# A change to a kernel

A Trainium2 kernel in raw Bass. Each change is traced through the code before it is run; then its result is given, and at the end why.

## The inputs

From the reference program:

~~~python
kernel_name = 'mk_hybrid_d1_jaxref_r8_3cb341'
~~~

The reference program's inputs, by name, type and shape:

~~~text
L0_attn_a_x: float32 [2, 1024, 128]
L0_attn_a_W_q: float32 [1024, 128]
L0_attn_a_W_k: float32 [1024, 128]
L0_attn_a_W_v: float32 [1024, 128]
L0_attn_a_W_o: float32 [128, 1024]
L0_attn_b_W_Iq: float32 [128, 128]
L0_attn_b_W_Ik: float32 [128, 128]
L0_attn_b_W_Iw: float32 [4, 128]
L0_attn_b_gate_bias: float32 [4]
L0_attn_b_head_importance_bias: float32 [16]
L0_attn_b_W_q: float32 [128, 128]
L0_attn_b_W_k: float32 [128, 128]
L0_attn_b_W_v: float32 [128, 128]
L0_attn_b_W_gv: float32 [128, 128]
L0_attn_b_W_go: float32 [128, 128]
L0_attn_b_W_o: float32 [128, 128]
L0_ffn_router_w: float32 [8, 128]
L0_ffn_W1: float32 [8, 128, 512]
L0_ffn_b1: float32 [8, 512]
L0_ffn_W2: float32 [8, 512, 128]
L0_ffn_b2: float32 [8, 128]
~~~

## The kernel

This version passes the check below. Parts that the changes do not touch are left out, as marked.

~~~python
from contextlib import ExitStack
import concourse.bass as bass
import numpy as np
from concourse import mybir
F32 = mybir.dt.float32
BF16 = mybir.dt.bfloat16
I32 = mybir.dt.int32
ALU = mybir.AluOpType
ACT = mybir.ActivationFunctionType
AX_X = mybir.AxisListType.X
P = 128
BATCH, SEQ, D = 2, 1024, 128
TOKENS = BATCH * SEQ
TILES = TOKENS // P
QT = SEQ // P
GROUPS = TILES // 4
# ... lines 17 to 19 left out
HEADS, HD = 16, 8
IDX_HEADS, D_IDX = 4, 32
HPI = HEADS // IDX_HEADS
# ... lines 23 to 25 left out
PAIRS = BATCH * IDX_HEADS
SPLITS = 6
Q_PART = [0, 1, 2, 0, 1, 0]
K_PART = [0, 0, 0, 1, 1, 2]
M_ROWS = 2
STACK = M_ROWS + SPLITS * HD
VW = HD + 1
MASKED = -1.0e30
TAKEN = -3.0e38
FUTURE = -2.0e38
FLOOR = -1.0e38
# ... lines 37 to 42 stand in the diff
EREST = CAP - EROWS
ORDER = [0, 2, 4, 6, 7, 5, 3, 1]
UNITS = [(hi, qt) for hi in range(IDX_HEADS) for qt in ORDER]
# ... lines 46 to 63 left out
EGROUPS = [(0, 512 * g, [P] * 4) for g in range(4)] + [
    (e, TOKENS + (e - 1) * CAP, [P, P, EREST]) for e in range(1, EXPERTS)]
EGROUPS = EGROUPS[4:] + EGROUPS[:4]
ETILE = []
_n = 0
for _g in EGROUPS:
# ... lines 70 to 75 stand in the diff
        self.index, self.engine, self.nth, self.count = {}, [], [], {"act": 0, "dve": 0}
    def add(self, key, engine):
        self.index[key] = len(self.engine)
        self.engine.append(engine)
        self.count[engine] += 1
        self.nth.append(self.count[engine])
    def fill(self, pe, key):
        n = self.index[key]
        if n >= 8:
            pe.wait_ge(self.freed[self.engine[n - 8]], self.nth[n - 8])
        return n % 8
    def read(self, engine, key):
        n = self.index[key]
        engine.wait_ge(self.ready, n + 1)
        return n % 8
def hybrid_block(nc, x, Wq_a, Wk_a, Wv_a, Wo_a, W_Iq, W_Ik, gate_bias, W_q, W_k, W_v, W_gv, W_go, W_o,
                 router_w, W1, b1, W2, b2, rope_cos, rope_sin, out):
    with ExitStack() as ctx:
        def sb(name, shape, dt=F32):
            return ctx.enter_context(nc.sbuf_tensor(name, shape, dt))
        def sem(name):
            return ctx.enter_context(nc.semaphore(name))
        def dram(name, shape, dt=F32):
            return nc.dram_tensor(name, shape, dt, kind="Internal").ap()
        PS = ctx.enter_context(nc.psum_tensor("PS", [P, 8, 512], F32))
        ident = sb("ident", [P, P])
# ... lines 102 to 108 stand in the diff
        X = sb("X", [P, TILES, D])
        XN = sb("XN", [P, TILES, D])
        XNT = sb("XNT", [P, TOKENS])
        stats = sb("stats", [P, TILES, 6])
        meanvar = sb("meanvar", [P, TILES, 2])
        std = sb("std", [P, TILES])
        rstd = sb("rstd", [P, TILES])
        eps = sb("eps", [P, 1])
        big = sb("big", [P, 3, 2048])
        wbT = sb("wbT", [P, 8, P])
        wswT = sb("wswT", [P, 2, P])
        rw = sb("rw", [EXPERTS, P])
        rwT = sb("rwT", [P, EXPERTS])
        b1r = sb("b1r", [EXPERTS * FC, P])
        b1T = sb("b1T", [P, EXPERTS * FC])
        b2r = sb("b2r", [1, EXPERTS * D])
        gbr = sb("gbr", [1, PAIRS])
        neg_gb = sb("neg_gb", [P, PAIRS])
# ... lines 127 to 130 left out
        arena = sb("arena", [P, 15360])
        wa = [arena[:, 1024 * i:1024 * (i + 1)].rearrange("p (c d) -> p c d", d=P) for i in range(4)]
        wb = arena[:, 4096:5120].rearrange("p (c d) -> p c d", d=P)
        wo_t = arena[:, 5120:6144].rearrange("p (c d) -> p c d", d=P)
        XG = arena[:, 0:GTILES * D].rearrange("p (j d) -> p j d", d=D)
# ... lines 136 to 142 stand in the diff
        BIAS = [arena[:, 7168 + 512 * i:7168 + 512 * (i + 1)].bitcast(BF16) for i in range(4)]
        KS = [arena[:, 9216 + 1024 * i:9216 + 1024 * (i + 1)].bitcast(BF16)
              .rearrange("p (a n) -> p a n", a=2) for i in range(2)]
        QSw = [arena[:, 11264 + 2048 * i:11264 + 2048 * (i + 1)] for i in range(2)]
        QS = [v.bitcast(BF16).rearrange("p (a b n) -> p a b n", a=2, b=2) for v in QSw]
# ... lines 148 to 152 left out
        VALL = sb("VALL", [P, PAIRS, QT, HPI, VW])
        OALL = XNT[:, :].rearrange("p (n t c) -> p n t c", n=PAIRS, t=QT)
        GO = big[:, 0, :].rearrange("p (t d) -> p t d", d=D)
# ... lines 156 to 164 stand in the diff
        mh = [sb(f"mh{i}", [P, 2, P], BF16) for i in range(2)]
        rden = sb("rden", [P, HPI])
        lg = sb("lg", [P, TILES, EXPERTS])
        r8a = sb("r8a", [P, TILES, EXPERTS])
        r8b = sb("r8b", [P, TILES, EXPERTS])
        ex = sb("ex", [P, TILES, EXPERTS])
# ... lines 171 to 177 stand in the diff
        pos = sb("pos", [P, TILES], I32)
        XS = dram("XS", [SLOTS, D])
# ... lines 180 to 183 left out
        wa_loaded = [sem(f"wa_loaded{i}") for i in range(4)]
        small_loaded = sem("small_loaded")
        experts_loaded = sem("experts_loaded")
        consts_set = sem("consts_set")
# ... lines 188 to 190 left out
        ps_ready = sem("ps_ready")
        act_freed, dve_freed = sem("act_freed"), sem("dve_freed")
        var_ready, std_ready, xn_ready, xnT_ready = sem("var_ready"), sem("std_ready"), sem("xn_ready"), sem("xnT_ready")
        dve_step = sem("dve_step")
        prepared = sem("prepared")
# ... lines 196 to 208 stand in the diff
        staged_qkv = [sem(f"staged_qkv{s}") for s in range(2)]
        ld_ready, expk_ready, nexp_ready, key_ready, top_step, bias_ready = (
            sem("ld_ready"), sem("expk_ready"), sem("nexp_ready"), sem("key_ready"), sem("top_step"), sem("bias_ready"))
        mx_ready, mx_read, mh_ready, mt_ready, mrow_ready = (
            sem("mx_ready"), sem("mx_read"), sem("mh_ready"), sem("mt_ready"), sem("mrow_ready"))
        key_step, bias_step, mx_step = sem("key_step"), sem("bias_step"), sem("mx_step")
        st_ready, prob_ready, pv_step, ot_ready, ft_ready, fin_step, o_ready = (
            sem("st_ready"), sem("prob_ready"), sem("pv_step"), sem("ot_ready"), sem("ft_ready"), sem("fin_step"), sem("o_ready"))
        o_stored = sem("o_stored")
        LOOP_SEMS = [ld_ready, expk_ready, nexp_ready, key_ready, top_step, bias_ready, mx_ready, mx_read, mh_ready,
                     mt_ready, mrow_ready, key_step, bias_step, mx_step, st_ready, prob_ready, pv_step, ot_ready, ft_ready,
                     fin_step, o_ready, o_stored]
# ... lines 221 to 227 stand in the diff
            for g in range(GROUPS):
                bk.add(("xT", k, g), "act")
# ... lines 230 to 232 left out
        def plan_ffn(f):
            bk.add(("logits", f), "dve")
# ... lines 235 to 240 stand in the diff
                for c in range(FC):
                    bk.add(("h", f, g, c), "act" if c % 2 else "dve")
# ... lines 243 to 246 left out
        for b in range(BATCH):
            bk.add(("G", b), "act")
            for i in range(4):
# ... lines 250 to 267 stand in the diff
        plan_residual(1)
        plan_xt(4)
        plan_ffn(1)
# ... lines 271 to 311 stand in the diff
            sp.dma_start(b1r[:, :], b1.rearrange("e (c p) -> (e c) p", p=P)).then_inc(small_loaded, 16)
            sp.dma_start(b2r[:, :], b2.rearrange("(a e) d -> a (e d)", a=1)).then_inc(small_loaded, 16)
# ... lines 314 to 322 stand in the diff
            whole = SLOTS // P
            sp.dma_start(XS[0:whole * P, :].rearrange("(p j) d -> p (j d)", p=P),
                         arena[:, 8192:8192 + whole * D]).then_inc(slots_zeroed, 16)
            sp.dma_start(XS[whole * P:SLOTS, :], arena[0:SLOTS - whole * P, 8192:8192 + D]).then_inc(slots_zeroed, 16)
# ... lines 327 to 345 left out
            sp.dma_start(rcos, rope_cos).then_inc(rope_loaded, 16)
            sp.dma_start(rsin, rope_sin).then_inc(rope_loaded, 16)
            for o in range(2):
                sp.wait_ge(idx_ready, GROUPS * (o + 1))
# ... lines 350 to 378 stand in the diff
                                 ).then_inc(o_stored, 16)
                sp.wait_ge(o_stored, 16 * IDX_HEADS)
                sp.wait_ge(iter_done, 4 * it + 4)
                sp.sem_inc(iter_seen, 1)
# ... lines 383 to 395 left out
        def _(pool):
            steps = [0]
            def step(ins):
                steps[0] += 1
                ins.then_inc(pool_step, 1)
# ... lines 401 to 406 stand in the diff
                           allow_small_or_imprecise_dtypes=True))
            for e in range(EXPERTS):
                step(pool.memset(pow16[:, e:e + 1], float(16 ** e)))
                step(pool.memset(slot_base[:, e:e + 1], float(TOKENS + (e - 1) * CAP if e else 0)))
# ... lines 411 to 418 stand in the diff
                step(pool.tensor_copy(ident4_b[:, h, :], ident[:, :]))
            settle()
            pool.sem_inc(consts_set, 1)
            pool.memset(arena[:, 8192:8192 + SLOTS // P * D], 0.0).then_inc(arena_zeroed, 1)
# ... lines 423 to 426 left out
            pool.sem_inc(consts_set, 1)
# ... lines 428 to 435 stand in the diff
                pool.wait_ge(scattered, 16 * TILES * (f + 1))
# ... lines 437 to 445 left out
            for s in range(2):
                step(pool.memset(KS[s][0:M_ROWS, :, :], 1.0))
# ... lines 448 to 453 stand in the diff
                    w = P * (qt + 1)
# ... lines 455 to 461 left out
                    pool.affine_select(out=kv[:, w - P:w], in_=kv[:, w - P:w], pattern=[[-1, P]], compare_op=ALU.is_ge,
                                       fill=FUTURE, base=0, channel_multiplier=1).then_inc(key_step, 1)
# ... lines 464 to 487 left out
                pool.sem_inc(iter_done, 1)
                pool.wait_ge(iter_go, it + 1)
                pool.sem_inc(iter_seen, 1)
# ... lines 491 to 518 stand in the diff
            for j, name in enumerate(("AT", "C")):
# ... lines 520 to 537 stand in the diff
                for i in range(4):
                    k = bk.read(act, ("U", b, i))
                    if b == 1 and i == 0:
                        act.wait_ge(ps_ready, bk.index[("M", 0)] + 1)
# ... lines 542 to 547 stand in the diff
                if f == 0:
# ... lines 549 to 552 left out
                for g, (e, s0, rows) in enumerate(EGROUPS):
                    n = sum(rows)
                    for c in range(1, FC, 2):
# ... lines 556 to 558 left out
                        act.activation(H[g % 2][:, c, 0:n], PS[:, k, 0:n], ACT.Relu,
                                       bias=b1T[:, FC * e + c:FC * e + c + 1]).then_inc(act_freed, 1)
# ... lines 561 to 565 left out
                    if rows[-1] < P:
                        act.copy(XG[0:rows[-1], j + full, :], y[0:rows[-1], full, :]).then_inc(h_ready, 1)
                    h_count[0] += 1 + (rows[-1] < P)
                    act.wait_ge(h_ready, h_count[0])
# ... lines 570 to 575 stand in the diff
            for o in range(2):
                for c in range(GROUPS):
                    k = bk.read(act, ("idx", o, c))
# ... lines 579 to 591 stand in the diff
                    hi, qt = UNITS[j]
# ... lines 593 to 639 left out
                act.wait_ge(ft_ready, NU)
# ... lines 641 to 647 stand in the diff
        def _(pe):
# ... lines 649 to 664 stand in the diff
                for a in range(4):
                    ins = pe.transpose(PS[:, k, P * a:P * a + P], wa[3][:, 4 * i + a, :], ident[:, :])
                ins.then_inc(ps_ready, 1)
# ... lines 668 to 715 left out
            def ffn(f, k_ln):
# ... lines 717 to 725 left out
                for g in range(GROUPS):
                    k = bk.fill(pe, ("keyrow", f, g))
                    for a in range(4):
# ... lines 729 to 734 stand in the diff
                    e, s0, rows = EGROUPS[g]
# ... lines 736 to 741 left out
                for g, (e, s0, rows) in enumerate(EGROUPS):
# ... lines 743 to 752 left out
                    for a, r in enumerate(rows):
                        y = PS[0:r, k, D * a:D * a + D]
                        mm(y, ones[0:1, 0:r], b2r[:, D * e:D * e + D], True, False)
# ... lines 756 to 761 stand in the diff
            for o in range(2):
                for c in range(GROUPS):
# ... lines 764 to 777 stand in the diff
            mm(PS[:, 6, 0:P], mh[0][:, 0, :], mh[0][:, 1, :])
            with pe.Fori(0, BATCH) as it:
                def loads(hi):
                    return 2 * it + (hi // 2 + 1)
                def indexer(j):
                    hi, qt = UNITS[j]
# ... lines 784 to 884 left out
        def _(dve):
            steps = [0]
            def step(ins):
                steps[0] += 1
                ins.then_inc(dve_step, 1)
            def settle():
                dve.wait_ge(dve_step, steps[0])
            def do(ins):
                step(ins)
                settle()
# ... lines 895 to 915 left out
            def over_tiles(v):
                return v.unsqueeze(1).to_broadcast([P, TILES, EXPERTS])
            def over_experts(v):
                return v.unsqueeze(2).to_broadcast([P, TILES, EXPERTS])
            def pick(dst, table):
                do(dve.tensor_tensor(r8b[:, :, :], og[:, 0, :, :], table, ALU.mult))
                do(dve.tensor_reduce(dst, r8b[:, :, :], AX_X, ALU.add))
            def ffn(f):
# ... lines 924 to 938 left out
                dve.sem_inc(onehot_ready, 1)
                pick(pw, over_tiles(pow16[:, :]))
                do(dve.tensor_tensor(skey[:, :], prob, pw, ALU.mult))
                dve.sem_inc(skey_ready, 1)
# ... lines 943 to 967 stand in the diff
                for e in range(2, EXPERTS):
# ... lines 969 to 979 stand in the diff
                        n = sum(rows)
# ... lines 981 to 991 left out
                for g in range(GROUPS):
                    xs = X[:, 4 * g:4 * g + 4, :]
                    ins = dve.tensor_tensor(xs, xs, XN[:, 4 * g:4 * g + 4, :], ALU.add)
# ... lines 995 to 1003 left out
            dve.wait_ge(prepared, 9)
# ... lines 1005 to 1039 stand in the diff
                    kv = KEY[j % 3][:, 0:P * (qt + 1)]
                    if r == 0:
# ... lines 1042 to 1057 left out
                def max_parts(j, part):
                    hl = mh[j % 2][:, :, :].rearrange("p a (b c) -> p a b c", b=2)
                    nm = negm[:, :].rearrange("p (a b) -> p a b", a=2)
                    if part == 0:
                        dve.wait_ge(mx_read, MX_BASE[j + 1])
                        if P * (UNITS[j][1] + 1) > 512:
                            ins = dve.tensor_tensor(negm[:, :], mx[:, 0, :], mx[:, 1, :], ALU.min)
# ... lines 1065 to 1144 left out
~~~

## The check

Each version is built for the chip and then run in the instruction-level simulator with its race detector on. The run must end, and the outputs must be finite and agree with the reference within bounds. A version can fail by a data race, a semaphore race, a deadlock, NaN or inf, wrong values, a read of memory that it has not written, or a refusal by the build. The simulator fills memory that was never written with NaN and refuses most reads of bytes that still belong to an earlier tile.

## Change 1, to the kernel above

~~~diff
--- before.py
+++ after.py
@@ -37,6 +37,7 @@
 SINK_KEY = 3.0e38
 EXPERTS, FF = 8, 512
 FC = FF // P
+HALF = TILES // 2
 CAP = 320
 SLOTS = TOKENS + (EXPERTS - 1) * CAP
 EROWS = 2 * P
@@ -70,6 +71,7 @@
     ETILE.append(_n)
     _n += len(_g[2])
 GTILES = _n
+ROPES = [(o, c) for b in range(BATCH) for o in range(2) for c in (2 * b, 2 * b + 1)]
 class Banks:
     def __init__(self, ready, freed):
         self.ready, self.freed = ready, freed
@@ -102,7 +104,8 @@
         ident_b = sb("ident_b", [P, P], BF16)
         ident4_b = sb("ident4_b", [P, HPI, P], BF16)
         ones = sb("ones", [P, P])
-        earlier = sb("earlier", [P, P])
+        later = sb("later", [P, P])
+        ones_b = sb("ones_b", [P, 1], BF16)
         expert_m8 = sb("expert_m8", [P, EXPERTS])
         pow16 = sb("pow16", [P, EXPERTS])
         slot_base = sb("slot_base", [P, EXPERTS])
@@ -136,7 +139,8 @@
         XGT = [arena[:, 4736 + 512 * i:4736 + 512 * (i + 1)] for i in range(2)]
         H = [arena[:, 5760 + 2048 * i:5760 + 2048 * (i + 1)].rearrange("p (f n) -> p f n", f=FC) for i in range(2)]
         KR = arena[:, 9856:9856 + 2048]
-        junk = arena[:, 11904:11904 + 2048]
+        ABOVE = [arena[:, 11904 + 512 * i:11904 + 512 * (i + 1)].bitcast(BF16) for i in range(3)]
+        TIED = [arena[:, 13440 + 64 * i:13440 + 64 * (i + 1)].bitcast(BF16) for i in range(2)]
         EXPK = [arena[:, 1024 * i:1024 * (i + 1)] for i in range(2)]
         KEY = [arena[:, 2048 + 1024 * i:2048 + 1024 * (i + 1)] for i in range(3)]
         PROB = [arena[:, 5120 + 512 * i:5120 + 512 * (i + 1)] for i in range(4)]
@@ -156,9 +160,10 @@
         SG = [sb(f"SG{i}", [P, D]) for i in range(2)]
         rcos = arena[:, 0:1024]
         rsin = arena[:, 1024:2048]
-        rt = [arena[:, 2048 + 512 * i:2048 + 512 * (i + 1)] for i in range(4)]
+        rsum = [arena[:, 2048 + 512 * i:2048 + 512 * (i + 1)] for i in range(3)]
+        rtmp = arena[:, 3584:4096]
         parts = [arena[:, 4096 + 768 * i:4096 + 768 * (i + 1)].bitcast(BF16)
-                 .rearrange("p (a n) -> p a n", a=3) for i in range(2)]
+                 .rearrange("p (a n) -> p a n", a=3) for i in range(3)]
         top8 = sb("top8", [P, 8])
         mx = sb("mx", [P, 2, HPI])
         negm = sb("negm", [P, HPI])
@@ -171,7 +176,6 @@
         og = sb("og", [P, 2, TILES, EXPERTS])
         r1 = sb("r1", [P, 8, TILES])
         skey = sb("skey", [P, TILES])
-        acc = sb("acc", [P, TILES, 3])
         cs = sb("cs", [P, 2, EXPERTS])
         ovr = sb("ovr", [P, EXPERTS])
         ovp = sb("ovp", [P, EXPERTS])
@@ -196,13 +200,17 @@
         g_ready, u_ready, m_ready = sem("g_ready"), sem("u_ready"), sem("m_ready")
         logit_ready, exp_ready, onehot_ready, skey_ready, kr_ready, pos_ready = (
             sem("logit_ready"), sem("exp_ready"), sem("onehot_ready"), sem("skey_ready"), sem("kr_ready"), sem("pos_ready"))
+        above_ready, above_read = sem("above_ready"), sem("above_read")
+        tied_ready, tied_read = sem("tied_ready"), sem("tied_read")
         scattered = sem("scattered")
         group_loaded = [sem(f"group_loaded{g}") for g in range(len(EGROUPS))]
         xgT_ready, h_ready, y_ready, y_stored, gathered = (
             sem("xgT_ready"), sem("h_ready"), sem("y_ready"), sem("y_stored"), sem("gathered"))
         idx_ready, idx_stored = sem("idx_ready"), sem("idx_stored")
         rope_loaded, parts_ready = sem("rope_loaded"), sem("parts_ready")
-        parts_stored = [sem(f"parts_stored{i}") for i in range(2)]
+        parts_stored = [sem(f"parts_stored{i}") for i in range(len(ROPES))]
+        rsum_ready, part0_ready, rest_ready, part1_ready = (
+            sem("rsum_ready"), sem("part0_ready"), sem("rest_ready"), sem("part1_ready"))
         sg_ready, v_ready = sem("sg_ready"), sem("v_ready")
         zero_rows_set, stack_ready = sem("zero_rows_set"), sem("stack_ready")
         staged_idx = [sem(f"staged_idx{s}") for s in range(2)]
@@ -221,7 +229,7 @@
         iter_done, iter_seen, iter_go = sem("iter_done"), sem("iter_seen"), sem("iter_go")
         res_ready, out_stored = sem("res_ready"), sem("out_stored")
         bk = Banks(ps_ready, {"act": act_freed, "dve": dve_freed})
-        PREP = ["wbT0", "wbT1", "small", "woT0", "woT1"] + [f"AT{i}" for i in range(4)] + [f"C{i}" for i in range(4)]
+        PREP = ["woT0", "woT1"] + [f"AT{i}" for i in range(4)] + [f"C{i}" for i in range(4)]
         for k in PREP:
             bk.add(k, "act")
         def plan_xt(k):
@@ -235,6 +243,8 @@
             bk.add(("counts", f), "dve")
             for g in range(GROUPS):
                 bk.add(("keyrow", f, g), "act")
+            for half in range(2):
+                bk.add(("rank", f, half), "dve")
             n = len(EGROUPS)
             bk.add(("gx", f, 0), "dve")
             for g in range(n):
@@ -250,18 +260,20 @@
                 bk.add(("U", b, i), "act")
             bk.add(("M", b), "act")
         plan_residual(0)
+        for k in ("wbT0", "wbT1", "small"):
+            bk.add(k, "act")
         plan_xt(1)
         plan_ffn(0)
         plan_xt(2)
         for o in range(2):
             for c in range(GROUPS):
                 bk.add(("idx", o, c), "act")
-        for o in range(2):
-            for c in range(GROUPS):
-                bk.add(("rope", o, c), "dve")
-                bk.add(("ropesw", o, c), "dve")
-        for t in range(TILES):
-            bk.add(("vg", t), "dve")
+        for o, c in ROPES:
+            bk.add(("rope", o, c), "dve")
+            bk.add(("ropesw", o, c), "dve")
+            if (o, c) == ROPES[len(ROPES) // 2 - 1]:
+                for t in range(TILES):
+                    bk.add(("vg", t), "dve")
         LOOP_START = len(bk.engine)
         loop_free = {e: bk.count[e] for e in ("act", "dve")}
         plan_xt(3)
@@ -271,41 +283,33 @@
         Y_STORES = 16 * sum(1 + (rows[-1] < P) for _, _, rows in EGROUPS)
         LN_AT = {0: 0, 1: 1, 2: 2, 4: 3}
         block = ctx.enter_context(nc.Block())
-        def stage_pair(sp, s, n):
+        stacks = dram("stacks", [BATCH, 2, IDX_HEADS, 2, 2, HD, SPLITS, SEQ], BF16)
+        stacks_by_row = stacks.rearrange("b o n a c d s t -> b o (n a c d) s t")
+        stacks_by_head = stacks.rearrange("b o n a c d s t -> b o n c (d s) a t")
+        idx_by_pair = dram("idx_by_pair", [2, PAIRS, D_IDX, SEQ])
+        STACK_RUNS = [[(0, 3, 0), (3, 2, 0), (5, 1, 0)], [(0, 3, 0), (3, 2, 1), (5, 1, 2)]]
+        VALLf = VALL[:, :, :, :, :].rearrange("p n t h v -> p (n t h v)")
+        def stage_pair(sp, s, b, hi):
+            n = IDX_HEADS * b + hi
             for o, dst in ((0, IQ[s]), (1, IK[s])):
-                sp.dma_start(dst, idx_n[o, n]).then_inc(staged_idx[s], 16)
-            for i in range(SPLITS):
-                for par in range(2):
-                    r = 64 * par + M_ROWS + HD * i
-                    sp.dma_start(QS[s][r:r + HD, :, par, :], part_n[n, 0, Q_PART[i], par]).then_inc(staged_qkv[s], 16)
-                    sp.dma_start(KS[s][r:r + HD, :, :], part_n[n, 1, K_PART[i], par]).then_inc(staged_qkv[s], 16)
+                sp.dma_start(dst, idx_by_pair[o, bass.ds(n, 1)].rearrange("n d t -> (n d) t")).then_inc(staged_idx[s], 16)
             for par in range(2):
                 r = 64 * par
+                for o, dst in ((0, QS[s][:, :, par, :]), (1, KS[s])):
+                    src = stacks_by_head[bass.ds(b, 1), o, hi, par].rearrange("b r a t -> (b r) a t")
+                    sp.dma_start(dst[r + M_ROWS:r + STACK, :, :], src).then_inc(staged_qkv[s], 16)
                 sp.dma_start(QS[s][r:r + M_ROWS, :, par, :], QS[s][r:r + M_ROWS, :, 1 - par, :]).then_inc(staged_qkv[s], 16)
             nv = QT * HPI * VW
             sp.dma_start(VA[s][:, :], VALLf[:, bass.ds(nv * n, nv)]).then_inc(staged_qkv[s], 16)
-        IDX_DMAS, QKV_DMAS = 2, 4 * SPLITS + 2 + 1
-        VALLf = VALL[:, :, :, :, :].rearrange("p n t h v -> p (n t h v)")
-        class Parts:
-            def __getitem__(self, k):
-                n, o, part, par = k
-                if isinstance(n, int):
-                    return parts_by_pair[n, o, part, :, par].rearrange("a d t -> d a t")
-                return parts_by_pair[bass.ds(n, 1), o, part, :, par].rearrange("n a d t -> d (n a) t")
-        class Idx:
-            def __getitem__(self, k):
-                o, n = k
-                if isinstance(n, int):
-                    return idx_by_pair[o, n]
-                return idx_by_pair[o, bass.ds(n, 1)].rearrange("n d t -> (n d) t")
-        part_n, idx_n = Parts(), Idx()
-        parts_by_pair = dram("parts_by_pair", [PAIRS, 2, 3, 2, 2, HD, SEQ], BF16)
-        idx_by_pair = dram("idx_by_pair", [2, PAIRS, D_IDX, SEQ])
+        IDX_DMAS, QKV_DMAS = 2, 7
         @block.sync
         def _(sp):
             xt = x.rearrange("b (t p) d -> p (b t) d", p=P)
             sp.dma_start(X[:, 0:8, :], xt[:, 0:8, :]).then_inc(x_loaded, 16)
             sp.dma_start(X[:, 8:16, :], xt[:, 8:16, :]).then_inc(x_loaded, 16)
+            sp.dma_start(wa[3].rearrange("p c d -> p (c d)"), Wo_a).then_inc(wa_loaded[3], 16)
+            for i, w in enumerate((Wq_a, Wk_a, Wv_a)):
+                sp.dma_start(wa[i], w.rearrange("(c p) d -> p c d", p=P)).then_inc(wa_loaded[i], 16)
             for i, w in enumerate((W_Iq, W_Ik, W_q, W_k, W_v, W_gv, W_go, W_o)):
                 sp.dma_start(wb[:, i, :], w).then_inc(small_loaded, 16)
             sp.dma_start(rw[:, :], router_w).then_inc(small_loaded, 16)
@@ -314,9 +318,6 @@
             for b in range(BATCH):
                 sp.dma_start(gbr[:, b * IDX_HEADS:(b + 1) * IDX_HEADS],
                              gate_bias.rearrange("(a e) -> a e", a=1)).then_inc(small_loaded, 16)
-            sp.dma_start(wa[3].rearrange("p c d -> p (c d)"), Wo_a).then_inc(wa_loaded[3], 16)
-            for i, w in enumerate((Wq_a, Wk_a, Wv_a)):
-                sp.dma_start(wa[i], w.rearrange("(c p) d -> p c d", p=P)).then_inc(wa_loaded[i], 16)
             sp.dma_start(W1s[:, :, :], W1.rearrange("e p f -> p e f")).then_inc(experts_loaded, 16)
             sp.dma_start(W2s[:, :, :, :], W2.rearrange("e (c p) d -> p e c d", p=P)).then_inc(experts_loaded, 16)
             sp.wait_ge(arena_zeroed, 1)
@@ -350,29 +351,30 @@
                 for b in range(BATCH):
                     sp.dma_start(idx_by_pair[o, b * IDX_HEADS:(b + 1) * IDX_HEADS].rearrange("n d t -> (n d) t"),
                                  big[:, o, b * SEQ:(b + 1) * SEQ]).then_inc(idx_stored, 16)
-            for o in range(2):
-                for c in range(GROUPS):
-                    i = GROUPS * o + c
-                    b, t0 = c // 2, (c % 2) * 512
-                    sp.wait_ge(parts_ready, i + 1)
-                    for a in range(3):
-                        for hi in range(IDX_HEADS):
-                            sp.dma_start(parts_by_pair[b * IDX_HEADS + hi, o, a].rearrange("a b d t -> (a b d) t")
-                                         [:, t0:t0 + 512], parts[i % 2][32 * hi:32 * hi + 32, a, :]
-                                         ).then_inc(parts_stored[i % 2], 16)
-            for i in range(2):
-                sp.wait_ge(parts_stored[i], 16 * 12 * GROUPS)
-            sp.wait_ge(idx_stored, 16 * 4)
-            sp.wait_ge(v_ready, TILES)
-            sp.wait_ge(stack_ready, 1)
-            stage_pair(sp, 0, 0)
+            for i, (o, c) in enumerate(ROPES):
+                t0 = (c % 2) * 512
+                sp.wait_ge(parts_ready, i + 1)
+                for s0, n, part in STACK_RUNS[o]:
+                    src = parts[i % 3][:, part:part + n, :]
+                    if n > 1 and o == 1:
+                        src = parts[i % 3][:, part:part + 1, :].to_broadcast([P, n, 512])
+                    sp.dma_start(stacks_by_row[c // 2, o][:, s0:s0 + n, t0:t0 + 512], src).then_inc(parts_stored[i], 16)
+                if i == len(ROPES) // 2 - 1:
+                    sp.wait_ge(idx_stored, 16 * 4)
+                    sp.wait_ge(v_ready, TILES)
+                    sp.wait_ge(stack_ready, 1)
+                    for k in range(i + 1):
+                        sp.wait_ge(parts_stored[k], 16 * len(STACK_RUNS[0]))
+                    stage_pair(sp, 0, 0, 0)
+            for k in range(len(ROPES) // 2, len(ROPES)):
+                sp.wait_ge(parts_stored[k], 16 * len(STACK_RUNS[0]))
             def iteration(it, last):
                 n0 = IDX_HEADS * it
-                stage_pair(sp, 1, n0 + 1)
+                stage_pair(sp, 1, it, 1)
                 for hi in range(IDX_HEADS):
                     if hi < 2 or (hi == 2 and not last):
                         sp.wait_ge(pv_step, KB_BASE[QT * (hi + 1)] * HPI)
-                        stage_pair(sp, hi % 2, n0 + hi + 2)
+                        stage_pair(sp, hi % 2, it + (hi + 2) // IDX_HEADS, (hi + 2) % IDX_HEADS)
                 for hi in range(IDX_HEADS):
                     sp.wait_ge(o_ready, QT * (hi + 1))
                     sp.dma_start(XNT[:, bass.ds(256 * (n0 + hi), 256)], OST[hi][:, :, :].rearrange("p t c -> p (t c)")
@@ -401,6 +403,7 @@
             def settle():
                 pool.wait_ge(pool_step, steps[0])
             step(pool.memset(ones[:, :], 1.0))
+            step(pool.memset(ones_b[:, :], 1.0))
             step(pool.memset(ident[:, :], 0.0))
             step(pool.memset(eps[:, :], LN_EPS))
             step(pool.iota(expert_m8[:, :], [[1, EXPERTS]], base=-EXPERTS, channel_multiplier=0,
@@ -411,8 +414,8 @@
             settle()
             step(pool.affine_select(out=ident[:, :], in_=ident[:, :], pattern=[[-1, P]], compare_op=ALU.not_equal,
                                     fill=1.0, base=0, channel_multiplier=1))
-            step(pool.affine_select(out=earlier[:, :], in_=ones[:, :], pattern=[[-1, P]], compare_op=ALU.is_gt,
-                                    fill=0.0, base=0, channel_multiplier=1))
+            step(pool.affine_select(out=later[:, :], in_=ones[:, :], pattern=[[1, P]], compare_op=ALU.is_gt,
+                                    fill=0.0, base=0, channel_multiplier=-1))
             settle()
             step(pool.tensor_copy(ident_b[:, :], ident[:, :]))
             for h in range(HPI):
@@ -428,8 +431,9 @@
             def move_tokens(f):
                 if f == 0:
                     pool.wait_ge(slots_zeroed, 32)
-                pool.wait_ge(pos_ready, f + 1)
                 for t in range(TILES):
+                    if t % HALF == 0:
+                        pool.wait_ge(pos_ready, 2 * f + t // HALF + 1)
                     pool.indirect_dma_start(out=XS[:, :], out_offset=bass.IndirectOffsetOnAxis(ap=pos[:, t:t + 1], axis=0),
                                             in_=XN[:, t, :], in_offset=None).then_inc(scattered, 16)
                 pool.wait_ge(y_stored, Y_STORES * (f + 1))
@@ -448,6 +452,11 @@
                 step(pool.memset(KS[s][64:64 + M_ROWS, :, :], 1.0))
             settle()
             pool.sem_inc(stack_ready, 1)
+            for i in range(len(ROPES)):
+                pool.wait_ge(part1_ready, i + 1)
+                pool.tensor_tensor(parts[i % 3][:, 2, :], rsum[i % 3], parts[i % 3][:, 1, :], ALU.subtract
+                                   ).then_inc(parts_ready, 1)
+            pool.wait_ge(parts_ready, len(ROPES))
             with pool.Fori(0, BATCH) as it:
                 def key(j):
                     hi, qt = UNITS[j]
@@ -491,28 +500,12 @@
             move_tokens(1)
         @block.scalar
         def _(act):
-            def copy_out(key, dst, src, done, func=ACT.Copy, **kw):
-                act.activation(dst, src, func, **kw).then_inc(done, 1)
-            for i in range(2):
-                k = bk.read(act, f"wbT{i}")
-                src = PS[:, k, :].rearrange("p (a d) -> p a d", d=P)
-                act.copy(wbT[:, 4 * i:4 * i + 4, :], src).then_inc(prepared, 1)
-                if i == 0:
-                    for o in range(2):
-                        pr = src[:, 2 + o, :].rearrange("p (c r) -> p c r", r=2)
-                        dw = wswT[:, o, :].rearrange("p (c r) -> p c r", r=2)
-                        act.copy(dw[:, :, 0], pr[:, :, 1]).then_inc(prepared, 1)
-                        act.copy(dw[:, :, 1], pr[:, :, 0]).then_inc(prepared, 1)
-                    act.wait_ge(prepared, 5)
-                else:
-                    act.wait_ge(prepared, 6)
-                act.sem_inc(act_freed, 1)
-            k = bk.read(act, "small")
-            act.copy(rwT[:, :], PS[:, k, 0:EXPERTS]).then_inc(prepared, 1)
-            act.copy(b1T[:, :], PS[:, k, 64:64 + EXPERTS * FC]).then_inc(prepared, 1)
-            act.mul(neg_gb[:, :], PS[:, k, 128:128 + PAIRS], -1.0).then_inc(prepared, 1)
-            act.wait_ge(prepared, 9)
-            act.sem_inc(act_freed, 1)
+            def deviations(k):
+                act.wait_ge(var_ready, k + 1)
+                if k == 0:
+                    act.wait_ge(consts_set, 1)
+                act.activation(std[:, :], meanvar[:, :, 1], ACT.Sqrt, bias=eps[:, 0:1]).then_inc(std_ready, 1)
+            deviations(0)
             for i in range(2):
                 k = bk.read(act, f"woT{i}")
                 act.copy(wo_t[:, 4 * i:4 * i + 4, :], PS[:, k, :].rearrange("p (a d) -> p a d", d=P)).then_inc(act_freed, 1)
@@ -520,18 +513,15 @@
                 for i in range(4):
                     k = bk.read(act, f"{name}{i}")
                     act.copy(big[:, j, 512 * i:512 * i + 512], PS[:, k, :]).then_inc(act_freed, 1)
-            def transposed(k):
-                if k in (0, 1, 2, 4):
-                    act.wait_ge(var_ready, LN_AT[k] + 1)
-                    if k == 0:
-                        act.wait_ge(consts_set, 1)
-                    act.activation(std[:, :], meanvar[:, :, 1], ACT.Sqrt, bias=eps[:, 0:1]).then_inc(std_ready, 1)
+            def transposed(k, norm=True):
+                if norm:
+                    deviations(LN_AT[k])
                 if k == 3:
                     act.wait_ge(xn_ready, TILES * (k + 1))
                 for g in range(GROUPS):
                     b = bk.read(act, ("xT", k, g))
                     act.copy(XNT[:, 512 * g:512 * g + 512], PS[:, b, :]).then_inc(act_freed, 1)
-            transposed(0)
+            transposed(0, False)
             for b in range(BATCH):
                 k = bk.read(act, ("G", b))
                 act.copy(G[:, b, :], PS[:, k, 0:P]).then_inc(act_freed, 1)
@@ -542,6 +532,14 @@
                     act.copy(big[:, 2, 512 * i:512 * i + 512], PS[:, k, :]).then_inc(act_freed, 1)
                 k = bk.read(act, ("M", b))
                 act.mul(M[:, b, :], PS[:, k, 0:P], DK_A ** -0.5).then_inc(act_freed, 1)
+            def values_and_gates():
+                act.wait_ge(idx_stored, 64)
+                for t in range(TILES):
+                    k = bk.read(act, ("vg", t))
+                    act.activation(GO[:, t, :], PS[:, k, 256:384], ACT.Sigmoid).then_inc(sg_ready, 1)
+                    if t >= 2:
+                        act.wait_ge(v_ready, t - 1)
+                    act.activation(SG[t % 2][:, :], PS[:, k, 128:256], ACT.Sigmoid).then_inc(sg_ready, 1)
             def ffn(f):
                 act.wait_ge(logit_ready, f + 1)
                 act.activation(ex[:, :, :], r8a[:, :, :], ACT.Exp).then_inc(exp_ready, 1)
@@ -570,6 +568,26 @@
                     act.sem_inc(act_freed, 1)
                     act.sem_inc(y_ready, 1)
             h_count = [0]
+            for i in range(2):
+                k = bk.read(act, f"wbT{i}")
+                src = PS[:, k, :].rearrange("p (a d) -> p a d", d=P)
+                act.copy(wbT[:, 4 * i:4 * i + 4, :], src).then_inc(prepared, 1)
+                if i == 0:
+                    for o in range(2):
+                        pr = src[:, 2 + o, :].rearrange("p (c r) -> p c r", r=2)
+                        dw = wswT[:, o, :].rearrange("p (c r) -> p c r", r=2)
+                        act.copy(dw[:, :, 0], pr[:, :, 1]).then_inc(prepared, 1)
+                        act.copy(dw[:, :, 1], pr[:, :, 0]).then_inc(prepared, 1)
+                    act.wait_ge(prepared, 5)
+                else:
+                    act.wait_ge(prepared, 6)
+                act.sem_inc(act_freed, 1)
+            k = bk.read(act, "small")
+            act.copy(rwT[:, :], PS[:, k, 0:EXPERTS]).then_inc(prepared, 1)
+            act.copy(b1T[:, :], PS[:, k, 64:64 + EXPERTS * FC]).then_inc(prepared, 1)
+            act.mul(neg_gb[:, :], PS[:, k, 128:128 + PAIRS], -1.0).then_inc(prepared, 1)
+            act.wait_ge(prepared, 9)
+            act.sem_inc(act_freed, 1)
             transposed(1)
             ffn(0)
             transposed(2)
@@ -579,13 +597,17 @@
                     act.copy(big[:, o, 512 * c:512 * c + 512], PS[:, k, :]).then_inc(idx_ready, 1)
                     act.wait_ge(idx_ready, GROUPS * o + c + 1)
                     act.sem_inc(act_freed, 1)
-            act.wait_ge(idx_stored, 64)
-            for t in range(TILES):
-                k = bk.read(act, ("vg", t))
-                act.activation(GO[:, t, :], PS[:, k, 256:384], ACT.Sigmoid).then_inc(sg_ready, 1)
-                if t >= 2:
-                    act.wait_ge(v_ready, t - 1)
-                act.activation(SG[t % 2][:, :], PS[:, k, 128:256], ACT.Sigmoid).then_inc(sg_ready, 1)
+            for i in range(len(ROPES) + 1):
+                if i < len(ROPES):
+                    act.wait_ge(rsum_ready, i + 1)
+                    if i >= 3:
+                        act.wait_ge(parts_stored[i - 3], 16 * len(STACK_RUNS[0]))
+                    act.copy(parts[i % 3][:, 0, :], rsum[i % 3]).then_inc(part0_ready, 1)
+                if i >= 1:
+                    act.wait_ge(rest_ready, i)
+                    act.copy(parts[(i - 1) % 3][:, 1, :], rsum[(i - 1) % 3]).then_inc(part1_ready, 1)
+                if i == len(ROPES) // 2 - 1:
+                    values_and_gates()
             act.wait_ge(dve_freed, loop_free["dve"])
             with act.Fori(0, BATCH) as it:
                 def expk(j):
@@ -641,7 +663,7 @@
                 act.sem_inc(iter_done, 1)
                 act.wait_ge(iter_go, it + 1)
                 act.sem_inc(iter_seen, 1)
-            transposed(3)
+            transposed(3, False)
             transposed(4)
             ffn(1)
         @block.tensor
@@ -649,16 +671,6 @@
             def mm(out_, lhsT, rhs, start=True, stop=True):
                 return pe.matmul(out_, lhsT, rhs, start=start, stop=stop, skip_group_check=True)
             pe.wait_ge(consts_set, 1)
-            pe.wait_ge(small_loaded, 16 * 13)
-            for i in range(2):
-                k = bk.fill(pe, f"wbT{i}")
-                for a in range(4):
-                    ins = pe.transpose(PS[:, k, P * a:P * a + P], wb[:, 4 * i + a, :], ident[:, :])
-                ins.then_inc(ps_ready, 1)
-            k = bk.fill(pe, "small")
-            pe.transpose(PS[:, k, 0:EXPERTS], rw[:, :], ident[0:EXPERTS, 0:EXPERTS])
-            pe.transpose(PS[:, k, 64:64 + EXPERTS * FC], b1r[:, :], ident[0:EXPERTS * FC, 0:EXPERTS * FC])
-            mm(PS[:, k, 128:128 + PAIRS], ones[0:1, :], gbr[:, :]).then_inc(ps_ready, 1)
             pe.wait_ge(wa_loaded[3], 16)
             for i in range(2):
                 k = bk.fill(pe, f"woT{i}")
@@ -729,6 +741,23 @@
                         t = 4 * g + a
                         ins = pe.transpose(PS[:, k, P * a:P * a + P], skey[:, t:t + 1].to_broadcast([P, P]), ident[:, :])
                     ins.then_inc(ps_ready, 1)
+                for half in range(2):
+                    k = bk.fill(pe, ("rank", f, half))
+                    for j in range(TILES):
+                        n = (2 * f + half) * TILES + j
+                        pe.wait_ge(above_ready, n + 1)
+                        for t in range(HALF):
+                            ins = mm(PS[:, k, t:t + 1], ABOVE[n % 3][:, P * t:P * t + P], ones_b[:, :],
+                                     j == 0 and t == 0, j == TILES - 1)
+                        ins.then_inc(above_read, 1)
+                        if j // HALF == half:
+                            m = (2 * f + half) * HALF + j % HALF
+                            pe.wait_ge(tied_ready, m + 1)
+                            t = j % HALF
+                            mm(PS[:, k, t:t + 1], TIED[m % 2], ones_b[:, :], False, False).then_inc(tied_read, 1)
+                    pe.wait_ge(above_read, (2 * f + half + 1) * TILES)
+                    pe.wait_ge(tied_read, (2 * f + half + 1) * HALF)
+                    pe.sem_inc(ps_ready, 1)
                 if f == 0:
                     pe.wait_ge(experts_loaded, 32)
                 def gx(g):
@@ -756,6 +785,16 @@
                         for c in range(FC):
                             ins = mm(y, H[g % 2][:, c, P * a:P * a + r], W2s[:, e, c, :], False, c == FC - 1)
                     ins.then_inc(ps_ready, 1)
+            pe.wait_ge(small_loaded, 16 * 13)
+            for i in range(2):
+                k = bk.fill(pe, f"wbT{i}")
+                for a in range(4):
+                    ins = pe.transpose(PS[:, k, P * a:P * a + P], wb[:, 4 * i + a, :], ident[:, :])
+                ins.then_inc(ps_ready, 1)
+            k = bk.fill(pe, "small")
+            pe.transpose(PS[:, k, 0:EXPERTS], rw[:, :], ident[0:EXPERTS, 0:EXPERTS])
+            pe.transpose(PS[:, k, 64:64 + EXPERTS * FC], b1r[:, :], ident[0:EXPERTS * FC, 0:EXPERTS * FC])
+            mm(PS[:, k, 128:128 + PAIRS], ones[0:1, :], gbr[:, :]).then_inc(ps_ready, 1)
             transposes(1)
             ffn(0, 1)
             transposes(2)
@@ -764,14 +803,14 @@
                     after_act(("xT", 2, c))
                     k = bk.fill(pe, ("idx", o, c))
                     mm(PS[:, k, :], wbT[:, o, :], XNT[:, 512 * c:512 * c + 512]).then_inc(ps_ready, 1)
-            for o in range(2):
-                for c in range(GROUPS):
-                    for name, w in (("rope", wbT[:, 2 + o, :]), ("ropesw", wswT[:, o, :])):
-                        k = bk.fill(pe, (name, o, c))
-                        mm(PS[:, k, :], w, XNT[:, 512 * c:512 * c + 512]).then_inc(ps_ready, 1)
-            for t in range(TILES):
-                k = bk.fill(pe, ("vg", t))
-                mm(PS[:, k, 0:384], XNT[:, P * t:P * t + P], wbT[:, 4:7, :]).then_inc(ps_ready, 1)
+            for i, (o, c) in enumerate(ROPES):
+                for name, w in (("rope", wbT[:, 2 + o, :]), ("ropesw", wswT[:, o, :])):
+                    k = bk.fill(pe, (name, o, c))
+                    mm(PS[:, k, :], w, XNT[:, 512 * c:512 * c + 512]).then_inc(ps_ready, 1)
+                if i == len(ROPES) // 2 - 1:
+                    for t in range(TILES):
+                        k = bk.fill(pe, ("vg", t))
+                        mm(PS[:, k, 0:384], XNT[:, P * t:P * t + P], wbT[:, 4:7, :]).then_inc(ps_ready, 1)
             pe.wait_ge(act_freed, loop_free["act"])
             pe.wait_ge(dve_freed, loop_free["dve"])
             pe.wait_ge(stack_ready, 1)
@@ -943,25 +982,9 @@
                 k = bk.read(dve, ("counts", f))
                 dve.tensor_reduce(cs[:, :, :], PS[:, k, 0:2 * P].rearrange("p (a t e) -> p a e t", a=2, e=EXPERTS),
                                   AX_X, ALU.add).then_inc(dve_freed, 1)
-                do(dve.memset(acc[:, :, :], 0.0))
-                dve.wait_ge(act_freed, bk.nth[bk.index[("keyrow", f, GROUPS - 1)]])
-                for t in range(TILES):
-                    own = skey[:, t:t + 1]
-                    if t:
-                        step(dve.tensor_scalar(junk[:, 0:P * t], KR[:, 0:P * t], own, 0.0, ALU.is_ge, ALU.add,
-                                               accum_out=acc[:, t, 0:1]))
-                        settle()
-                    step(dve.tensor_scalar(junk[:, P * t:TOKENS], KR[:, P * t:TOKENS], own, 0.0, ALU.is_gt, ALU.add,
-                                           accum_out=acc[:, t, 1:2]))
-                    settle()
-                    step(dve.scalar_tensor_tensor(out=junk[:, P * t:P * t + P], in0=KR[:, P * t:P * t + P], scalar=own,
-                                                  in1=earlier[:, :], op0=ALU.is_equal, op1=ALU.mult,
-                                                  accum_out=acc[:, t, 2:3]))
-                    settle()
-                do(dve.tensor_reduce(rin, acc[:, :, :], AX_X, ALU.add))
-                pick(base, over_tiles(cs[:, 1, :]))
-                do(dve.tensor_tensor(rin, rin, base, ALU.subtract))
-                do(dve.tensor_scalar(dropped, rin, float(CAP), None, ALU.is_ge))
+                suffix, diff = pw, over
+                dve.wait_ge(dve_freed, bk.nth[bk.index[("counts", f)]])
+                pick(suffix, over_tiles(cs[:, 1, :]))
                 do(dve.tensor_scalar(ovr[:, :], cs[:, 0, :], -float(CAP), 0.0, ALU.add, ALU.max))
                 do(dve.memset(ovp[:, 0:1], 0.0))
                 do(dve.tensor_scalar(ovp[:, 1:2], cs[:, 0, 0:1], -float(CAP), None, ALU.add))
@@ -969,11 +992,38 @@
                     do(dve.tensor_tensor(ovp[:, e:e + 1], ovp[:, e - 1:e], ovr[:, e - 1:e], ALU.add))
                 pick(base, over_tiles(slot_base[:, :]))
                 pick(over, over_tiles(ovp[:, :]))
-                do(dve.tensor_tensor(over, over, base, ALU.subtract))
-                do(dve.tensor_tensor(over, over, dropped, ALU.mult))
-                do(dve.tensor_tensor(base, base, rin, ALU.add))
-                do(dve.tensor_tensor(base, base, over, ALU.add))
-                dve.tensor_copy(pos[:, :], base).then_inc(pos_ready, 1)
+                do(dve.tensor_tensor(diff, over, base, ALU.subtract))
+                for half in range(2):
+                    c0 = HALF * P * half
+                    for j in range(TILES):
+                        n = (2 * f + half) * TILES + j
+                        if n >= 3:
+                            dve.wait_ge(above_read, n - 2)
+                        if j < 2:
+                            dve.wait_ge(act_freed, bk.nth[bk.index[("keyrow", f, 2 * half + 1)]])
+                        own = skey[:, j:j + 1]
+                        cut = min(max(P * (j + 1) - c0, 0), HALF * P)
+                        if cut:
+                            ins = dve.tensor_scalar(ABOVE[n % 3][:, 0:cut], KR[:, c0:c0 + cut], own, None, ALU.is_lt)
+                        if cut < HALF * P:
+                            ins = dve.tensor_scalar(ABOVE[n % 3][:, cut:HALF * P], KR[:, c0 + cut:c0 + HALF * P], own,
+                                                    None, ALU.is_le)
+                        ins.then_inc(above_ready, 1)
+                        if j // HALF == half:
+                            m = (2 * f + half) * HALF + j % HALF
+                            if m >= 2:
+                                dve.wait_ge(tied_read, m - 1)
+                            dve.scalar_tensor_tensor(out=TIED[m % 2], in0=KR[:, P * j:P * j + P], scalar=own,
+                                                     in1=later[:, :], op0=ALU.is_equal, op1=ALU.mult
+                                                     ).then_inc(tied_ready, 1)
+                    k = bk.read(dve, ("rank", f, half))
+                    ts = slice(HALF * half, HALF * half + HALF)
+                    do(dve.tensor_tensor(rin[:, ts], PS[:, k, 0:HALF], suffix[:, ts], ALU.subtract))
+                    dve.sem_inc(dve_freed, 1)
+                    step(dve.scalar_tensor_tensor(out=dropped[:, ts], in0=rin[:, ts], scalar=float(CAP), in1=diff[:, ts],
+                                                  op0=ALU.is_ge, op1=ALU.mult))
+                    do(dve.tensor_tensor(base[:, ts], base[:, ts], rin[:, ts], ALU.add))
+                    dve.tensor_tensor(pos[:, ts], base[:, ts], dropped[:, ts], ALU.add).then_inc(pos_ready, 1)
                 for g in range(-1, len(EGROUPS)):
                     if g >= 0:
                         e, s0, rows = EGROUPS[g]
@@ -1005,35 +1055,41 @@
             ffn(0)
             layer_norm(2)
             dve.wait_ge(rope_loaded, 32)
-            for o in range(2):
-                for c in range(GROUPS):
-                    i = GROUPS * o + c
-                    cols = slice((c % 2) * 512, (c % 2) * 512 + 512)
-                    k = bk.read(dve, ("rope", o, c))
-                    dve.tensor_tensor(rt[0], PS[:, k, :], rcos[:, cols], ALU.mult).then_inc(dve_freed, 1)
-                    k = bk.read(dve, ("ropesw", o, c))
-                    dve.tensor_tensor(rt[1], PS[:, k, :], rsin[:, cols], ALU.mult).then_inc(dve_freed, 1)
-                    dve.wait_ge(dve_freed, bk.nth[bk.index[("ropesw", o, c)]])
-                    do(dve.tensor_tensor(rt[0], rt[0], rt[1], ALU.add))
-                    if i >= 2:
-                        dve.wait_ge(parts_stored[i % 2], 16 * 12 * (i // 2))
-                    pt = parts[i % 2]
-                    do(dve.tensor_copy(pt[:, 0, :], rt[0]))
-                    do(dve.tensor_tensor(rt[0], rt[0], pt[:, 0, :], ALU.subtract))
-                    do(dve.tensor_copy(pt[:, 1, :], rt[0]))
-                    dve.tensor_tensor(pt[:, 2, :], rt[0], pt[:, 1, :], ALU.subtract).then_inc(parts_ready, 1)
-                    dve.wait_ge(parts_ready, i + 1)
-            dve.wait_ge(consts_set, 2)
-            for t in range(TILES):
-                k = bk.read(dve, ("vg", t))
-                dve.wait_ge(sg_ready, 2 * t + 2)
-                b, kb = t // QT, t % QT
-                dve.tensor_tensor(VALL[:, b * IDX_HEADS:(b + 1) * IDX_HEADS, kb, :, 0:HD],
-                                  PS[:, k, 0:P].rearrange("p (n h d) -> p n h d", n=IDX_HEADS, h=HPI),
-                                  SG[t % 2][:, :].rearrange("p (n h d) -> p n h d", n=IDX_HEADS, h=HPI),
-                                  ALU.mult).then_inc(v_ready, 1)
-                dve.wait_ge(v_ready, t + 1)
-                dve.sem_inc(dve_freed, 1)
+            def rotate(i):
+                o, c = ROPES[i]
+                cols = slice((c % 2) * 512, (c % 2) * 512 + 512)
+                if i >= 3:
+                    dve.wait_ge(parts_ready, i - 2)
+                k = bk.read(dve, ("rope", o, c))
+                dve.tensor_tensor(rsum[i % 3], PS[:, k, :], rcos[:, cols], ALU.mult).then_inc(dve_freed, 1)
+                k = bk.read(dve, ("ropesw", o, c))
+                if i:
+                    dve.wait_ge(rsum_ready, i)
+                dve.tensor_tensor(rtmp, PS[:, k, :], rsin[:, cols], ALU.mult).then_inc(dve_freed, 1)
+                dve.wait_ge(dve_freed, bk.nth[bk.index[("ropesw", o, c)]])
+                dve.tensor_tensor(rsum[i % 3], rsum[i % 3], rtmp, ALU.add).then_inc(rsum_ready, 1)
+            def values_and_gates():
+                dve.wait_ge(consts_set, 2)
+                for t in range(TILES):
+                    k = bk.read(dve, ("vg", t))
+                    dve.wait_ge(sg_ready, 2 * t + 2)
+                    b, kb = t // QT, t % QT
+                    dve.tensor_tensor(VALL[:, b * IDX_HEADS:(b + 1) * IDX_HEADS, kb, :, 0:HD],
+                                      PS[:, k, 0:P].rearrange("p (n h d) -> p n h d", n=IDX_HEADS, h=HPI),
+                                      SG[t % 2][:, :].rearrange("p (n h d) -> p n h d", n=IDX_HEADS, h=HPI),
+                                      ALU.mult).then_inc(v_ready, 1)
+                    dve.wait_ge(v_ready, t + 1)
+                    dve.sem_inc(dve_freed, 1)
+            for i in range(len(ROPES) + 1):
+                if i < len(ROPES):
+                    rotate(i)
+                if i >= 1:
+                    dve.wait_ge(part0_ready, i)
+                    dve.wait_ge(rsum_ready, i)
+                    v = rsum[(i - 1) % 3]
+                    dve.tensor_tensor(v, v, parts[(i - 1) % 3][:, 0, :], ALU.subtract).then_inc(rest_ready, 1)
+                if i == len(ROPES) // 2 - 1:
+                    values_and_gates()
             with dve.Fori(0, BATCH) as it:
                 def top(j, r):
                     hi, qt = UNITS[j]
~~~

### Trace

1. Inventory, in diff order.
- Module: HALF = 8; ROPES lists eight (o, c) pairs.
- Constants: `earlier` becomes `later`; `ones_b` (bf16) is added; `acc` goes.
- Arena: `junk` becomes ABOVE[3] (11904..13440) and TIED[2] (13440..13568). `rt` becomes rsum[3] (2048..3584) and rtmp (3584..4096). `parts` grows from 2 to 3 slots (4096..6400).
- Semaphores: above/tied pairs, eight `parts_stored`, rsum/part0/rest/part1.
- Bank plan: wbT0, wbT1 and small move behind residual 0; rank banks are added; ropes are split around vg.
- SP: DRAM `stacks`, new `stage_pair`, weight loads reordered, first stage moved inside the ROPES loop.
- Pool: part 2 subtraction, scatter waits by half.
- ACT: early `deviations(0)`, parts 0 and 1, moved wbT copies.
- PE: rank matmuls, moved transposes. DVE: rank comparisons, rotate/rest pipeline.

2. Bank order. The PE now issues woT, AT, C, the early work, then wbT0, wbT1, small, then `transposes(1)`. ACT reads in that order, and the plan adds the three keys after `plan_residual(0)`. `prepared` still reaches 1+4+1+3 = 9, and `dve.wait_ge(prepared, 9)` stands before ffn(0). ACT frees small before it copies xT 1, so a PE wait for xT 1 covers rwT and wbT. `small_loaded` is 8 + rw + b1r + b2r + 2 gbr = 13, as waited. The std for k = 0 is made once by `deviations(0)`, and k = 3 was never normalized there. This part holds.

3. Rank values. For source tile j, ABOVE[k, col] tests KR[col] < own, where own is token (j, k). Half 0, j = 0: cut = 128; tile 0 uses is_lt and tiles 1..7 use is_le. At j = 7, cut = 1024 and all columns use is_lt. Half 1, j = 8: cut = 1152 - 1024 = 128. j = 15 gives 1024. Tiles after j count ties, since the source is earlier. The same tile gets TIED with `later[k, col]` = col - k > 0. The sum equals the old is_ge/is_gt/equal count.

4. Rank PSUM bits. Only j = 0, t = 0 has start=True. Does t = 1 then add to stale data? The Trainium skill's PSUM page says `first_mm` clears the bits over the bank and later matmuls overwrite where a bit is clear, so columns 1..7 overwrite at j = 0 and add afterwards. TIED always follows its column's first write. Output is [128,1] fp32 with bf16 operands on both sides.

5. Rank semaphores. DVE at n = 3 waits above_read 1, which is n = 0 done, matching three slots; TIED m = 2 waits tied_read 1, matching two. PE at n waits n+1. DVE issues TIED for j before ABOVE for j+1, so no cycle appears. `pe.sem_inc(ps_ready, 1)` comes after above_read 16, 32, … and tied_read 8, 16, …. KR for half 0 needs keyrows 0 and 1, and the wait names `2 * half + 1`. ABOVE[0] overlaps the zeroing source (8192..12416), but so does KR itself, whose writer has an `if f == 0:` line whose body is left out; the write of ABOVE follows that keyrow.

6. Position tail. `suffix` reuses pw after skey; diff is over - base before base changes. dropped = (rin >= CAP) * diff; pos = base + rin + dropped, as before. The `step` for dropped is covered by the following `do`, which waits the full count. Pool waits 2f+1 at t = 0 and 2f+2 at t = 8, matching two increments per f. Later uses of dropped or over in unprinted lines cannot be seen.

7. Rope pipeline. DVE i = 0: rsum[0], rtmp, rsum_ready 1. ACT part0 waits 1; DVE rest waits part0_ready 1; ACT part1 waits rest_ready 1; Pool waits part1_ready 1 and gives parts_ready 1. At i = 3, rsum[0] waits parts_ready 1 and ACT waits parts_stored[0] at 48 before parts[0]. At i = 7, ACT waits parts_stored[4]. Is the middle a deadlock? SP at i = 3 wants parts_ready 4; that needs ACT at i = 4, after values_and_gates. Those need idx_stored 64, issued before the ROPES loop, and the vg banks, which DVE reads after rest 2. PE issues vg before rope 4. It advances.

8. Stores and staging shapes. `stacks_by_row` gives [128, n, 512]. Q runs are parts 0,1,2 / 0,1 / 0, and K runs 0,0,0 / 1,1 / 2, equal to Q_PART and K_PART. The head view gives (d s) = 48 rows, with dst rows r+2..r+50. Q and K share the new row order, so the dot product is unchanged. DMAs: 2×(2+1)+1 = 7 for QKV. In the loop hi = 2 gives b = it+1, head 0.

9. Reuse of the arena at loop entry. Formerly every `parts_stored` wait stood before `stage_pair(sp, 0, 0)`, so anything that waited on pair 0's staging was also ordered after all part stores. Now pair 0 is staged at i = 3, after waits for parts_stored[0..3] only. The stores for i = 4..7 are issued later, and SP waits for them just before `iteration`, whose first staging is pair 1.
Which stores read what? i = 5 reads parts[2] (5632..6400), i = 6 reads parts[0] (4096..4864), i = 7 reads parts[1] (4864..5632).
Which loop writes land there? KEY[2] is 4096..5120; at j = 2, qt = ORDER[2] = 4, so 640 columns, 4096..4736, inside parts[0]. PROB[0] is 5120..5632, inside parts[1]; PROB[1] and PROB[2] meet parts[2].

10. Does another wait close it? Pool has `pool.wait_ge(parts_ready, len(ROPES))`, which says part 2 is written, not that the DMA has read it. ACT waits parts_stored up to [4]. PE waits act_freed, dve_freed and stack_ready. DVE enters its Fori with none. Units j = 0..7 all have hi = 0, hence need pair 0 only; pair 1, staged after the waits, is first needed at j = 8. SP's order does not help either: pair 0 was issued before those stores, and the Trainium skill's DMA page says only a completion semaphore orders DMAs. Loop bodies are partly left out, but being unchanged they can hardly name the new stores. So KEY[2] at j = 2 and the first PROB writes have no edge from stores 5, 6 and 7.

11. Other places. TIED and ABOVE give way to QS only after rank, through pos_ready and move_tokens. EXPK over rcos is covered by ACT's wait on loop_free["dve"]. rsum under KEY[0] is covered by Pool's parts_ready wait. SBUF growth is nil, as acc goes.

12. Weighing. The ranks, banks, shapes and counts agree. The one open edge is stores 5..7 reading `parts` against KEY[2] and PROB writes in the first units. In time the stores would probably finish first, so values would likely be right, but a detector that asks for an ordering should report it. The forecast is a data race, with some doubt over left-out loop lines.

Verdict before the run: it fails with a data race (chance of passing: 30 in 100).

### Result

The version failed with a data race.

~~~text
RaceCondition: Single-core race (core 0)
WRITE(arena) without proper synchronization with prior op READ(arena) that updates parts_stored6 to 48, but this WRITE only waited on parts_stored6 >= 0. The prior op is SDMA packets on HWDGE queue of SP (qSPDynamicHW) engines 0,1,2,3,4,5,6,7,8,9,10,11,12,13,14,15 (#94 on engine 0).
Prior Instruction I-176 :  SP DMACopy out=[dt.bfloat16@stacks_set+2364416:[[6144, 128], [1, 512]]] in=[dt.bfloat16@arena_set+9216:[[30720, 128], [1, 512]]] queue=qSPDynamicHW mode=Copy oob_is_err=True cce_op=AluOpType.bypass single_packet=False ant_dge_precooked=True  update:S[parts_stored6]+=16
Current Instruction I-582 :  PL TensorScalarPtr wait:S[nexp_ready]>=3 out=[dt.float32@arena_set+4096:[[15360, 128], [1, 640]]] in=[dt.float32@arena_set:[[15360, 128], [1, 640]], -100000000000000000000000000000000000000, 1] op0=AluOpType.max reverse0=False op1=AluOpType.subtract reverse1=False apply_transpose=False is_tensor_scalar_addr=False is_scalar_tensor_tensor=False is_tensor_tensor_scan=False negate_second_output=False  update:S[key_step]++1
~~~

## Trying a fix

Steps 9 and 10 found this. The prior read is a `parts[0]` store of i = 6; the current write is Pool's 640 columns of `KEY[2]`. The loop's writes need the last stores' completion before them: Pool's to `KEY[2]`, and those to `PROB`, likely ACT's.

~~~diff
--- before.py
+++ after.py
@@ -458,4 +458,6 @@
                                    ).then_inc(parts_ready, 1)
             pool.wait_ge(parts_ready, len(ROPES))
+            for k in range(len(ROPES) // 2, len(ROPES)):
+                pool.wait_ge(parts_stored[k], 16 * len(STACK_RUNS[0]))
             with pool.Fori(0, BATCH) as it:
                 def key(j):
@@ -610,4 +612,6 @@
                     values_and_gates()
             act.wait_ge(dve_freed, loop_free["dve"])
+            for k in range(len(ROPES) // 2, len(ROPES)):
+                act.wait_ge(parts_stored[k], 16 * len(STACK_RUNS[0]))
             with act.Fori(0, BATCH) as it:
                 def expk(j):
~~~

Each of `parts_stored[4..7]` reaches exactly 48 from three stores, and nothing printed resets it. Pool and ACT now enter their loops only after every late read of `parts`. SP issues these stores once `parts_ready` reaches 8, which Pool supplies before the new waits, so no cycle forms. The main risk is another race that this one hid, around the earlier staging of pair 0 or in left-out loop lines; passing remains likelier. Chance of passing: 80 in 100.

The patched version passed the check.

The pass confirms the fault cured, with more order than shown necessary: the Pool wait also holds `KEY[0]` and `KEY[1]`, the ACT wait also `EXPK`, giving up overlap with the late stores. Index 4 was already covered. The ACT hunk, untested alone, rests on a guess at left-out `PROB` lines. "once `parts_ready` reaches 8" holds for the last store; store i needs i + 1. The patched version was not run on a chip.

## Why change 1 failed

Before the change, SP waited for all part stores before `stage_pair(sp, 0, 0)`, and the first units need that pair, so its staging guarded the slots. The rule is in the Trainium skill's DMA page: only the full completion semaphore tells that a DMA is done. `parts_ready` says written, not read. On a chip a late store could send key bytes into `stacks`; not run.

The trace in hindsight. Steps 9 and 10 decided it, and for `KEY[2]` and store 6 they hold. Step 10's "being unchanged they can hardly name the new stores" rested on left-out loop lines; the message confirms it for Pool and store 6. The `PROB` overlaps with stores 5 and 7 are real by address, but the message does not name them, and the pass does not show whether they needed a wait in ACT. The pass of the patched version also bears out, in the simulator, what the trace found on the rank sums, the rope pipeline and the stack layout.

To carry over. When a staging DMA is moved ahead of the waits for earlier stores, check which consumers it releases, and whether any of them overwrites the source buffer of a store whose completion semaphore is now awaited only later.
